# A change to a kernel

A Trainium2 kernel in Tile. Each change is traced through the code before it is run; then its result is given, and at the end why.

## The reference

~~~python
import numpy as np
import jax
import jax.numpy as jnp
def _softmax(x, axis=-1):
    return jax.nn.softmax(x, axis=axis)
def _gelu(x):
    return jax.nn.gelu(x, approximate=True)
def _silu(x):
    return jax.nn.silu(x)
def _sigmoid(x):
    return jax.nn.sigmoid(x)
def _layernorm(x, axis=-1, eps=1e-05):
    m = jnp.mean(x, axis=axis, keepdims=True)
    v = jnp.var(x, axis=axis, keepdims=True)
    return (x - m) / jnp.sqrt(v + eps)
def _scatter_add(tgt, idx, src, axis=0):
    return tgt.at[idx].add(src)
def _segment_sum(src, seg, n):
    return jax.ops.segment_sum(src, seg, n)
kernel_name = 'mk_macaron_d1_jaxref_r4_72aa84'
def setup_inputs(seed: int=0):
    np.random.seed(seed)
    _w = jnp.asarray
    def _L0_attn_setup():
        import jax, jax.numpy as jnp
        import numpy as np
        B, S, D = (2, 512, 512)
        N_HEADS, N_KV_HEADS = (16, 4)
        HEAD_DIM = D // N_HEADS
        def _apply_rope(xh, positions):
            Dh = xh.shape[-1]
            half = Dh // 2
            freqs = 1.0 / 10000.0 ** (jnp.arange(half, dtype=jnp.float32) / half)
            angles = positions[:, None].astype(jnp.float32) * freqs[None, :]
            cos, sin = (jnp.cos(angles), jnp.sin(angles))
            xp = xh.reshape(*xh.shape[:-1], half, 2)
            x0, x1 = (xp[..., 0], xp[..., 1])
            r0 = x0 * cos - x1 * sin
            r1 = x0 * sin + x1 * cos
            return jnp.stack([r0, r1], axis=-1).reshape(xh.shape)
        key = jax.random.key(seed)
        ks = jax.random.split(key, 5)
        x = jax.random.normal(ks[0], (B, S, D), dtype=jnp.float32)
        W_q = jax.random.normal(ks[1], (D, D), dtype=jnp.float32) * 0.02
        W_k = jax.random.normal(ks[2], (D, N_KV_HEADS * HEAD_DIM), dtype=jnp.float32) * 0.02
        W_v = jax.random.normal(ks[3], (D, N_KV_HEADS * HEAD_DIM), dtype=jnp.float32) * 0.02
        W_o = jax.random.normal(ks[4], (D, D), dtype=jnp.float32) * 0.02
        return {'x': x, 'W_q': W_q, 'W_k': W_k, 'W_v': W_v, 'W_o': W_o}
    _L0_attn_in = _L0_attn_setup()
    def _L0_ffn_setup():
        import jax, jax.numpy as jnp
        import numpy as np
        def _sparsify_2to4(h):
            B, S, I = h.shape
            g = h.reshape(B, S, I // 4, 4)
            a = jnp.abs(g)
            _, idx = jax.lax.top_k(a, 2)
            pos = jnp.arange(4)
            mask = (pos == idx[..., 0:1]) | (pos == idx[..., 1:2])
            return (g * mask.astype(g.dtype)).reshape(B, S, I)
        key = jax.random.key(seed)
        k1, k2, k3, k4 = jax.random.split(key, 4)
        B, S, H, I = (4, 512, 512, 2048)
        x = jax.random.normal(k1, (B, S, H), dtype=jnp.float32)
        w_gate = jax.random.normal(k2, (H, I), dtype=jnp.float32) / np.sqrt(H)
        w_up = jax.random.normal(k3, (H, I), dtype=jnp.float32) / np.sqrt(H)
        w_down = jax.random.normal(k4, (I, H), dtype=jnp.float32) / np.sqrt(I)
        return {'x': x, 'w_gate': w_gate, 'w_up': w_up, 'w_down': w_down}
    _L0_ffn_in = _L0_ffn_setup()
    _d = {'L0_attn_x': _L0_attn_in['x'], 'L0_attn_W_q': _L0_attn_in['W_q'], 'L0_attn_W_k': _L0_attn_in['W_k'], 'L0_attn_W_v': _L0_attn_in['W_v'], 'L0_attn_W_o': _L0_attn_in['W_o'], 'L0_ffn_w_gate': _L0_ffn_in['w_gate'], 'L0_ffn_w_up': _L0_ffn_in['w_up'], 'L0_ffn_w_down': _L0_ffn_in['w_down']}
    _x0 = _d['L0_attn_x']
    _d['L0_attn_x'] = jax.random.normal(jax.random.fold_in(jax.random.key(seed), 1), (8, 512, 512), dtype=_x0.dtype)
    del _x0
    return _d
def reference(L0_attn_x, L0_attn_W_q, L0_attn_W_k, L0_attn_W_v, L0_attn_W_o, L0_ffn_w_gate, L0_ffn_w_up, L0_ffn_w_down):
    def _L0_attn_ref(x, W_q, W_k, W_v, W_o):
        import jax, jax.numpy as jnp
        import numpy as np
        B, S, D = (2, 512, 512)
        N_HEADS, N_KV_HEADS = (16, 4)
        HEAD_DIM = D // N_HEADS
        def _apply_rope(xh, positions):
            Dh = xh.shape[-1]
            half = Dh // 2
            freqs = 1.0 / 10000.0 ** (jnp.arange(half, dtype=jnp.float32) / half)
            angles = positions[:, None].astype(jnp.float32) * freqs[None, :]
            cos, sin = (jnp.cos(angles), jnp.sin(angles))
            xp = xh.reshape(*xh.shape[:-1], half, 2)
            x0, x1 = (xp[..., 0], xp[..., 1])
            r0 = x0 * cos - x1 * sin
            r1 = x0 * sin + x1 * cos
            return jnp.stack([r0, r1], axis=-1).reshape(xh.shape)
        b, s, d = x.shape
        positions = jnp.arange(s)
        rep = N_HEADS // N_KV_HEADS
        Q = (x @ W_q).reshape(b, s, N_HEADS, HEAD_DIM).transpose(0, 2, 1, 3)
        K = (x @ W_k).reshape(b, s, N_KV_HEADS, HEAD_DIM).transpose(0, 2, 1, 3)
        V = (x @ W_v).reshape(b, s, N_KV_HEADS, HEAD_DIM).transpose(0, 2, 1, 3)
        Qr = _apply_rope(Q, positions)
        K_rep = jnp.tile(K, (1, rep, 1, 1))
        V_rep = jnp.tile(V, (1, rep, 1, 1))
        Kr = _apply_rope(K_rep, positions)
        scores = jnp.einsum('bhqd,bhkd->bhqk', Qr, Kr) / HEAD_DIM ** 0.5
        weights = jax.nn.softmax(scores, axis=-1)
        out = jnp.einsum('bhqk,bhkd->bhqd', weights, V_rep)
        out = out.transpose(0, 2, 1, 3).reshape(b, s, d)
        return out @ W_o
    def _L0_ffn_ref(x, w_gate, w_up, w_down):
        import jax, jax.numpy as jnp
        import numpy as np
        def _sparsify_2to4(h):
            B, S, I = h.shape
            g = h.reshape(B, S, I // 4, 4)
            a = jnp.abs(g)
            _, idx = jax.lax.top_k(a, 2)
            pos = jnp.arange(4)
            mask = (pos == idx[..., 0:1]) | (pos == idx[..., 1:2])
            return (g * mask.astype(g.dtype)).reshape(B, S, I)
        h = jax.nn.silu(jnp.einsum('bsh,hi->bsi', x, w_gate)) * jnp.einsum('bsh,hi->bsi', x, w_up)
        h_sparse = _sparsify_2to4(h)
        return jnp.einsum('bsi,ih->bsh', h_sparse, w_down)
    x = L0_attn_x
    x = x + 0.5 * _L0_ffn_ref(_layernorm(x, axis=-1), L0_ffn_w_gate, L0_ffn_w_up, L0_ffn_w_down)
    x = x + _L0_attn_ref(_layernorm(x, axis=-1), L0_attn_W_q, L0_attn_W_k, L0_attn_W_v, L0_attn_W_o)
    x = x + 0.5 * _L0_ffn_ref(_layernorm(x, axis=-1), L0_ffn_w_gate, L0_ffn_w_up, L0_ffn_w_down)
    return x
_drawn_inputs = setup_inputs
def setup_inputs(seed=0):
    import zlib
    import numpy as np
    out = dict(_drawn_inputs(seed))
    spreads = {}
    factors = {'L0_attn_W_q': 8.0, 'L0_attn_W_k': 8.0, 'L0_attn_W_v': 5.002, 'L0_attn_W_o': 5.093}
    for name, (base, spread) in spreads.items():
        noise = np.random.default_rng([zlib.crc32(name.encode()), seed]).standard_normal(out[name].shape)
        drawn = base * np.exp(spread * noise) if base else spread * noise
        out[name] = jnp.asarray(drawn.astype(out[name].dtype))
    for name, factor in factors.items():
        out[name] = (out[name] * factor).astype(out[name].dtype)
    return out
~~~

## The kernel

This version passes the check below. Lines that stand in the diff are not repeated here, as marked.

~~~python
import math
from contextlib import ExitStack
from functools import partial
import concourse.bass as bass
import concourse.tile as tile
from concourse import mybir
from concourse._compat import with_exitstack
from concourse.masks import make_identity
FP = mybir.dt.float32
BF = mybir.dt.bfloat16
AF = mybir.ActivationFunctionType
ALU = mybir.AluOpType
AX = mybir.AxisListType
PSUM = bass.MemoryType.PSUM
P = 128
N_HEADS, N_KV, HD = 16, 4, 32
EPS = 1e-5
SWAP = [i ^ 1 for i in range(32)]
@with_exitstack
def macaron_block(
    ctx: ExitStack,
    tc: tile.TileContext,
    x: bass.AP,
    w_gate: bass.AP,
    w_up: bass.AP,
    w_down: bass.AP,
    w_q: bass.AP,
    w_k: bass.AP,
    w_v: bass.AP,
    w_o: bass.AP,
    rope: bass.AP,
    out: bass.AP,
):
    nc = tc.nc
    B, S, D = x.shape
    ND = D // P
    NT = S // P
    NCH = w_gate.shape[0]
    KV = N_KV * HD
    HALF = S // 2
    const = ctx.enter_context(tc.tile_pool(name="const", bufs=1))
    dram = ctx.enter_context(tc.tile_pool(name="dram", bufs=1, space=bass.MemoryType.DRAM))
    xp = ctx.enter_context(tc.tile_pool(name="xp", bufs=1))
    xtp = ctx.enter_context(tc.tile_pool(name="xtp", bufs=2))
    hp = ctx.enter_context(tc.tile_pool(name="hp", bufs=3))
    ep = ctx.enter_context(tc.tile_pool(name="ep", bufs=2))
    wdp = ctx.enter_context(tc.tile_pool(name="wdp", bufs=3))
    sp = ctx.enter_context(tc.tile_pool(name="sp", bufs=1))
# ... lines 49 to 69 stand in the diff
        tokens.append([x[b], *between, out[b]])
    def load_x(b, i):
        xb = xp.tile([P, NT, D], FP, tag="x", name="x")
        for t in range(NT):
            nc.sync.dma_start(out=xb[:, t, :], in_=tokens[b][i][t * P : (t + 1) * P, :])
        return xb
    xs = {(0, 0): load_x(0, 0)}
    wg, wu = [], []
    for c in range(NCH):
        g = [const.tile([P, ND, P], FP, name=f"wg_{c}_{r}") for r in range(4)]
        u = [const.tile([P, ND, P], FP, name=f"wu_{c}_{r}") for r in range(4)]
        for r in range(4):
            nc.sync.dma_start(out=g[r], in_=w_gate[c, r])
# ... lines 83 to 121 stand in the diff
                nc.gpsimd.tensor_tensor(q, r0, r0, ALU.mult)
# ... lines 123 to 159 stand in the diff
                    nc.gpsimd.tensor_tensor(sums[:, 2], h11, h12, ALU.add)
                else:
                    nc.gpsimd.tensor_tensor(sums[:, 1], h21, h22, ALU.add)
# ... lines 163 to 170 stand in the diff
        ("11", "12-22", ((0, 1, 1), (1, 1, 1))),
        ("11+12", "22", ((0, 0, -1), (0, 1, 1))),
        ("22", "21-11", ((0, 0, 1), (1, 0, 1))),
        ("21+22", "11", ((1, 0, 1), (1, 1, -1))),
        ("11+22", "11+22", ((0, 0, 1), (1, 1, 1))),
# ... lines 176 to 193 stand in the diff
            yield 1
    def down_weights(g, name):
        w = wdp.tile([P, 4, HD2], FP, tag="wd", name="wd")
        if (g, name) in combined:
            nc.sync.dma_start(out=w, in_=combined[g, name])
        else:
            i = int(name[0]) - 1
            for q in range(2):
                nc.sync.dma_start(
                    out=w[:, 2 * q : 2 * q + 2, :], in_=w_down[2 * g + q][:, i::2, i * HD2 : (i + 1) * HD2]
                )
        return w
    def ffn(b, final, last):
        xT = normed[b, final]["xT"]
        done = tokens[b][3 if final else 1]
        def store(xb, ts):
            for t in ts:
                nc.sync.dma_start(out=done[t * P : (t + 1) * P, :], in_=xb[:, t, :])
        def products(hs, g):
            operands = []
            def load():
                if len(operands) < len(PRODUCTS):
                    operands.append(down_weights(g, PRODUCTS[len(operands)][1]))
            def product(i):
                name, _, quarters = PRODUCTS[i]
                y = ps_mm.tile([P, 2, HD2], FP, tag="mm", name="y")
                for t in range(2):
                    for n in range(4):
                        h, e = hs[n // 2]
                        if name in ("11+22", "21+22", "11+12"):
                            part = e[:, ("11+22", "21+22", "11+12").index(name), n % 2, :]
                        else:
                            row, col = int(name[0]) - 1, int(name[1]) - 1
                            part = h[:, 2 * (n % 2) + col, row * HALF : (row + 1) * HALF]
                        nc.tensor.matmul(
                            out=y[:, t, :],
                            lhsT=part[:, t * P : (t + 1) * P],
                            rhs=operands[i][:, n, :],
                            start=(n == 0),
                            stop=(n == 3),
                        )
                load()
                xb = xs[b, final]
                for half, side, sign in quarters:
                    to = xb[:, 2 * half : 2 * half + 2, side * HD2 : (side + 1) * HD2]
                    nc.vector.scalar_tensor_tensor(to, y, 0.5 * sign, to, ALU.mult, ALU.add)
                if g == NCH // 2 - 1 and i >= 5:
# ... lines 241 to 247 stand in the diff
            for r in range(4):
                nc.tensor.matmul(
                    out=y, lhsT=h[:, r, t * P : (t + 1) * P], rhs=w[:, r, :], start=(r == 0), stop=(r == 3)
                )
            nc.vector.scalar_tensor_tensor(xb[:, t, :], y, 0.5, xb[:, t, :], ALU.mult, ALU.add)
            if c == NCH - 1:
                store(xb, (t,))
        def hidden(h, c, r, cols):
            n = cols.stop - cols.start
            gate = ps_mm.tile([P, n], FP, tag="mm", name="gate")
            up = ps_mm.tile([P, n], FP, tag="mm", name="up")
            for ps, w in ((gate, wg[c][r]), (up, wu[c][r])):
                for k in range(ND):
                    nc.tensor.matmul(
                        out=ps, lhsT=w[:, k, :], rhs=xT[:, k, cols], start=(k == 0), stop=(k == ND - 1)
                    )
                if ps is gate:
                    nc.scalar.activation(h[:, r, cols], gate, AF.Silu)
                else:
                    nc.vector.tensor_tensor(h[:, r, cols], h[:, r, cols], up, ALU.mult)
                yield n / S
        hs = []
        for c in range(NCH):
            plain = last and c >= NCH - 2
            parts = 2 if last and c == NCH - 1 else 1
            h = hp.tile([P, 4, S], FP, tag="h", name="h")
            if plain:
                w = pp.tile([P, 4, D], FP, tag="p", name="wd_plain")
                nc.sync.dma_start(out=w, in_=w_down[c])
                e = None
            else:
                e = ep.tile([P, 3, 2, HALF], FP, tag="e", name="e")
# ... lines 280 to 315 stand in the diff
            nc.sync.dma_start(
                out=wa[:, :, at : at + src.shape[1]], in_=src.rearrange("(c p) n -> p c n", p=P)
            )
# ... lines 319 to 325 stand in the diff
        v = qkvp.tile([P, NT, KV], FP, tag="v", name="v")
        def projected(dst, at, scale):
            ps = ps_mm.tile([P, S], FP, tag="mm", name="proj")
            for k in range(ND):
# ... lines 330 to 341 stand in the diff
                nc.tensor.matmul(
                    out=vps[:, t, :],
                    lhsT=xT[:, k, t * P : (t + 1) * P],
                    rhs=wa[:, k, D + KV : D + 2 * KV],
                    start=(k == 0),
# ... lines 347 to 354 stand in the diff
                nc.tensor.matmul(
# ... lines 356 to 371 stand in the diff
            for kv, rows in enumerate(heads):
                nc.tensor.matmul(
                    out=st[:, kv, :], lhsT=kT[rows, t * P : (t + 1) * P], rhs=qT[rows, c, :], start=True, stop=False
                )
            for kv in range(N_KV):
# ... lines 377 to 440 stand in the diff
                    out=y, lhsT=qT[:, k, t * P : (t + 1) * P], rhs=wo[:, k, :D], start=(k == 0), stop=(k == ND - 1)
# ... lines 442 to 494 stand in the diff
    half = HD // 2
    freqs = np.float32(1.0) / np.float32(10000.0) ** (np.arange(half, dtype=np.float32) / np.float32(half))
    angles = np.arange(seq, dtype=np.float32)[None, :] * np.repeat(freqs, 2)[:, None]
    sign = np.where(np.arange(HD) % 2 == 0, np.float32(-1), np.float32(1))[:, None]
    tables = np.stack([np.cos(angles), sign * np.sin(angles)])
    return np.ascontiguousarray(np.tile(tables, (1, P // HD, 1)).astype(np.float32))
def kernel(**inputs):
    import numpy as np
    import concourse.bacc as bacc
    from concourse.bass_utils import run_bass_kernel_spmd
    def given(name):
        return np.asarray(inputs[name])
    x = given("L0_attn_x")
    B, S, D = x.shape
    def by_groups(w):
        ff = w.shape[1]
        w = w.reshape(D // P, P, ff // (4 * P), P, 4)
        return w.transpose(2, 4, 1, 0, 3)
    w_down = given("L0_ffn_w_down")
    laid_out = {
        "x": x,
        "w_gate": by_groups(given("L0_ffn_w_gate")),
        "w_up": by_groups(given("L0_ffn_w_up")),
        "w_down": w_down.reshape(w_down.shape[0] // (4 * P), P, 4, D),
        "w_q": given("L0_attn_W_q"),
        "w_k": given("L0_attn_W_k"),
        "w_v": given("L0_attn_W_v"),
        "w_o": given("L0_attn_W_o"),
        "rope": _rope_tables(S),
    }
    nc = bacc.Bacc("TRN2", target_bir_lowering=False, num_devices=1)
    arrays, args = {}, []
    for name, a in laid_out.items():
        a = np.ascontiguousarray(a)
        arrays[f"in_{name}"] = a
        args.append(nc.dram_tensor(f"in_{name}", a.shape, mybir.dt.from_np(a.dtype), kind="ExternalInput").ap())
    args.append(nc.dram_tensor("out_0", (B, S, D), FP, kind="ExternalOutput").ap())
    with tile.TileContext(nc) as tc:
        macaron_block(tc, *args)
    r = run_bass_kernel_spmd(nc, [arrays], core_ids=[0])
    return r.results[0]["out_0"]
~~~

## The check

Each version is built for the chip and then run in the instruction-level simulator with its race detector on. The run must end, and the outputs must be finite and agree with the reference within bounds. A version can fail by a data race, a semaphore race, a deadlock, NaN or inf, wrong values, a read of memory that it has not written, or a refusal by the build. The simulator fills memory that was never written with NaN and refuses most reads of bytes that still belong to an earlier tile. Tile gives a tile its slot at its first write; tiles of one tag take their slots in the order in which the code first writes them, while other ready work may be reordered; a deadlock over slots is found when the kernel is built.

## Change 1, to the kernel above

~~~diff
--- before.py
+++ after.py
@@ -49,21 +49,13 @@
     wap = ctx.enter_context(tc.tile_pool(name="wap", bufs=1))
     qkvp = ctx.enter_context(tc.tile_pool(name="qkvp", bufs=1))
     pp = ctx.enter_context(tc.tile_pool(name="pp", bufs=2))
-    work = ctx.enter_context(tc.tile_pool(name="work", bufs=4))
-    small = ctx.enter_context(tc.tile_pool(name="small", bufs=3))
+    xnp = ctx.enter_context(tc.tile_pool(name="xnp", bufs=4))
+    work = ctx.enter_context(tc.tile_pool(name="work", bufs=2))
+    small = ctx.enter_context(tc.tile_pool(name="small", bufs=4))
     ps_mm = ctx.enter_context(tc.tile_pool(name="ps_mm", bufs=3, space=PSUM))
     ps_sc = ctx.enter_context(tc.tile_pool(name="ps_sc", bufs=1, space=PSUM))
     ps_acc = ctx.enter_context(tc.tile_pool(name="ps_acc", bufs=1, space=PSUM))
-    ident = const.tile([P, P], FP, name="ident")
-    make_identity(nc, ident)
-    identb = const.tile([P, P], BF, name="identb")
-    nc.vector.tensor_copy(identb, ident)
-    ones = const.tile([P, P], BF, name="ones")
-    nc.vector.memset(ones, 1.0)
-    ones32 = const.tile([P, HD], FP, name="ones32")
-    nc.vector.memset(ones32, 1.0)
-    minus_half = const.tile([P, 1], FP, name="minus_half")
-    nc.vector.memset(minus_half, -0.5)
+    ctx.enter_context(tc.manual_schedule())
     tokens = []
     for b in range(B):
         between = [dram.tile([S, D], FP, name=f"x{i}_{b}") for i in (1, 2)]
@@ -83,39 +75,41 @@
             nc.sync.dma_start(out=u[r], in_=w_up[c, r])
         wg.append(g)
         wu.append(u)
-    pieces = []
-    for i in range(2):
-        z = const.tile([P, NT, N_KV, HD], BF, name=f"z_{i}")
-        nc.vector.memset(z, 0.0)
-        pieces.append(z)
-    n_copies = [0]
-    def evacuate(dst, src):
-        n_copies[0] += 1
-        if n_copies[0] % 2:
-            nc.scalar.copy(dst, src)
-        else:
-            nc.vector.tensor_copy(dst, src)
+    ident = const.tile([P, P], FP, name="ident")
+    make_identity(nc, ident)
+    minus_half = const.tile([P, 1], FP, name="minus_half")
+    nc.vector.memset(minus_half, -0.5)
+    ones = const.tile([P, P], BF, name="ones")
+    nc.vector.memset(ones, 1.0)
+    ones32 = const.tile([P, HD], FP, name="ones32")
+    nc.vector.memset(ones32, 1.0)
+    dummy = const.tile([P, 1], FP, name="dummy")
+    nc.vector.memset(dummy, 0.0)
+    z = const.tile([P, NT, N_KV, HD], BF, name="z")
+    nc.vector.memset(z, 0.0)
+    identb = const.tile([P, P], BF, name="identb")
+    def function(f):
+        nc.scalar.activation(dummy, dummy, f)
     def transposed(parts):
         kind = parts[0].dtype
         tr = ps_mm.tile([P, 4, P], kind, tag="mm", name="tr")
         for c, part in enumerate(parts):
             nc.tensor.transpose(tr[:, c, :], part, ident if kind == FP else identb)
         return tr
-    def layernorm_t(xb, got, src=None):
+    def layernorm_t(got, tag, src=None, xb=None):
         got["xT"] = xT = xtp.tile([P, ND, S], FP, tag="xT", name="xT")
+        xn, scale, shift = [], [], []
         for t in range(NT):
-            xn = work.tile([P, D], FP, tag="w", name="xn")
+            xn.append(xnp.tile([P, D], FP, tag=tag, name="xn"))
             if xb is None:
-                nc.sync.dma_start(out=xn, in_=src[t * P : (t + 1) * P, :])
-                xt = xn
-            else:
-                xt = xb[:, t, :]
+                nc.sync.dma_start(out=xn[t], in_=src[t * P : (t + 1) * P, :])
+        def moments(t):
             st = small.tile([P, 6], FP, tag="st", name="st")
-            nc.vector.bn_stats(out=st, in_=xt)
+            nc.vector.bn_stats(out=st, in_=xn[t] if xb is None else xb[:, t, :])
             mv = small.tile([P, 2], FP, tag="mv", name="mv")
             nc.vector.bn_aggr(out=mv, in_=st)
-            rs = small.tile([P, 3], FP, tag="rs", name="rs")
-            va, r0, q = rs[:, 0:1], rs[:, 1:2], rs[:, 2:3]
+            rs = small.tile([P, 4], FP, tag="rs", name="rs")
+            va, r0, q, nb = rs[:, 0:1], rs[:, 1:2], rs[:, 2:3], rs[:, 3:4]
             nc.gpsimd.tensor_scalar(va, mv[:, 1:2], EPS, None, ALU.add)
             nc.gpsimd.tensor_tensor(r0, va, minus_half, ALU.pow)
             for _ in range(2):
@@ -123,37 +117,80 @@
                 nc.gpsimd.tensor_tensor(q, q, va, ALU.mult)
                 nc.gpsimd.tensor_scalar(q, q, -0.5, 1.5, ALU.mult, ALU.add)
                 nc.gpsimd.tensor_tensor(r0, r0, q, ALU.mult)
-            nc.vector.tensor_scalar(xn, xt, mv[:, 0:1], r0, ALU.subtract, ALU.mult)
-            yield 1
-            tr = transposed([xn[:, c * P : (c + 1) * P] for c in range(ND)])
-            evacuate(xT[:, :, t * P : (t + 1) * P], tr)
-            yield 1
+            nc.gpsimd.tensor_tensor(nb, mv[:, 0:1], r0, ALU.mult)
+            nc.gpsimd.tensor_scalar(nb, nb, -1.0, None, ALU.mult)
+            scale.append(r0)
+            shift.append(nb)
+        def normalise(t):
+            nc.scalar.activation(
+                xn[t], xn[t] if xb is None else xb[:, t, :], AF.Identity, bias=shift[t], scale=scale[t]
+            )
+        def turn(t):
+            tr = transposed([xn[t][:, c * P : (c + 1) * P] for c in range(ND)])
+            if t % 2 and xb is not None:
+                nc.vector.tensor_copy(xT[:, :, t * P : (t + 1) * P], tr)
+            else:
+                nc.scalar.copy(xT[:, :, t * P : (t + 1) * P], tr)
+        if xb is None:
+            yield 2
+            yield 2
+            for pair in range(3):
+                if pair:
+                    normalise(2 * pair - 2)
+                    normalise(2 * pair - 1)
+                if pair < 2:
+                    moments(2 * pair)
+                    moments(2 * pair + 1)
+                yield 1
+                if pair:
+                    turn(2 * pair - 2)
+                    turn(2 * pair - 1)
+                    if pair == 2:
+                        yield 2
+        else:
+            for t in range(NT):
+                moments(t)
+            for t in range(NT):
+                normalise(t)
+                turn(t)
+    thin = {"steps": iter(()), "halves": 2}
     def keep_two_of_four(h, sums=None, halves=(0, 1)):
+        thin["halves"] = halves[0]
+        def magnitudes(half):
+            a = sp.tile([P, 4, HALF], FP, tag="a", name="a")
+            nc.scalar.activation(a, h[:, :, half * HALF : (half + 1) * HALF], AF.Abs)
+            return a
+        a = magnitudes(halves[0])
         for half in halves:
-            cols = slice(half * HALF, (half + 1) * HALF)
-            hh = h[:, :, cols]
-            a = sp.tile([P, 4, HALF], FP, tag="a", name="a")
-            nc.scalar.activation(a, hh, AF.Abs)
+            hh = h[:, :, half * HALF : (half + 1) * HALF]
+            yield
             m = sp.tile([P, 8, HALF], BF, tag="m", name="m")
             g01, g23, g02, g13, g03, g12, s0, s1 = (m[:, i, :] for i in range(8))
             nc.vector.tensor_tensor(m[:, 0:2, :], a[:, 0:4:2, :], a[:, 1:4:2, :], ALU.is_ge)
+            yield
             nc.vector.tensor_tensor(m[:, 2:4, :], a[:, 0:2, :], a[:, 2:4, :], ALU.is_ge)
+            yield
             nc.vector.tensor_tensor(g03, a[:, 0, :], a[:, 3, :], ALU.is_ge)
             nc.vector.tensor_tensor(g12, a[:, 1, :], a[:, 2, :], ALU.is_ge)
+            if half != halves[-1]:
+                a = magnitudes(half + 1)
             yield
             nc.vector.tensor_tensor(s0, g01, g02, ALU.add)
+            nc.vector.tensor_tensor(s1, g12, g13, ALU.add)
             nc.vector.tensor_tensor(s0, s0, g03, ALU.add)
-            nc.vector.tensor_tensor(s1, g12, g13, ALU.add)
             nc.vector.tensor_tensor(s1, s1, g01, ALU.subtract)
+            yield
             nc.vector.tensor_tensor(g02, g02, g12, ALU.add)
+            nc.vector.tensor_tensor(g03, g03, g13, ALU.add)
             nc.vector.tensor_tensor(g02, g23, g02, ALU.subtract)
-            nc.vector.tensor_tensor(g03, g03, g13, ALU.add)
             nc.vector.tensor_tensor(g03, g03, g23, ALU.add)
             yield
             for r, (s, op, n) in enumerate(
                 ((s0, ALU.is_ge, 2.0), (s1, ALU.is_ge, 1.0), (g02, ALU.is_ge, 0.0), (g03, ALU.is_le, 1.0))
             ):
                 nc.vector.scalar_tensor_tensor(hh[:, r, :], s, n, hh[:, r, :], op, ALU.mult)
+                if r == 1:
+                    yield
             if sums is not None:
                 (h11, h21), (h12, h22) = ([h[:, i::2, :HALF], h[:, i::2, HALF:]] for i in range(2))
                 if half == 0:
@@ -163,8 +200,13 @@
                     nc.gpsimd.tensor_tensor(sums[:, 0], h11, h22, ALU.add)
                     nc.gpsimd.tensor_tensor(h12, h12, h22, ALU.subtract)
                     nc.gpsimd.tensor_tensor(h21, h21, h11, ALU.subtract)
-            yield
-    sparsity = [iter(())]
+            thin["halves"] = half + 1
+    def advance(steps):
+        for _ in range(steps):
+            next(thin["steps"], None)
+    def need(halves):
+        while thin["halves"] < halves and next(thin["steps"], "end") != "end":
+            pass
     owed = []
     HD2 = D // 2
     PRODUCTS = (
@@ -176,18 +218,21 @@
         ("12-22", "21+22", ((0, 0, 1),)),
         ("21-11", "11+12", ((1, 1, 1),)),
     )
+    SUMS = ("11+22", "12-22", "21-11", "11+12", "21+22")
     combined = {
         (g, name): dram.tile([P, 4, HD2], FP, name=f"wd_{g}_{i}")
         for g in range(NCH // 2)
-        for i, name in enumerate(("11+22", "12-22", "21-11", "11+12", "21+22"))
+        for i, name in enumerate(SUMS)
     }
     def combine_down():
         for c in range(NCH):
             raw = pp.tile([P, 4, D], FP, tag="p", name="raw")
             nc.sync.dma_start(out=raw, in_=w_down[c])
+            yield 2
+            yield 2
             quarter = {f"{i + 1}{j + 1}": raw[:, i::2, j * HD2 : (j + 1) * HD2] for i in range(2) for j in range(2)}
             sums = wap.tile([P, 6, 2, HD2], FP, tag="wa", name="sums")
-            for i, name in enumerate(("11+22", "12-22", "21-11", "11+12", "21+22")):
+            for i, name in enumerate(SUMS):
                 op = ALU.add if name[2] == "+" else ALU.subtract
                 nc.vector.tensor_tensor(sums[:, i], quarter[name[:2]], quarter[name[3:]], op)
                 nc.sync.dma_start(out=combined[c // 2, name][:, c % 2 * 2 : c % 2 * 2 + 2, :], in_=sums[:, i])
@@ -241,7 +286,7 @@
                     store(xb, (0, 1) if i == 5 else (2, 3))
             for _ in range(3):
                 load()
-            return [partial(product, i) for i in range(len(PRODUCTS))]
+            return [(1 if i < 2 else 2, partial(product, i)) for i in range(len(PRODUCTS))]
         def down(h, w, c, t):
             xb = xs[b, final]
             y = ps_mm.tile([P, D], FP, tag="mm", name="y")
@@ -280,36 +325,25 @@
             for part in range(parts):
                 cols = slice(part * S // parts, (part + 1) * S // parts)
                 for r in range(4):
-                    for groups in hidden(h, c, r, cols):
-                        yield groups
-                        next(sparsity[0], None)
-                    if c % 2 == 0:
-                        n = 0 if r == 0 else 2
-                    elif part == 0 and r == 0:
-                        n = 1
-                    else:
-                        n = 2 if part == parts - 1 and r in (1, 2) else 0
-                    for y in owed[:n]:
-                        y()
-                        yield 1
-                    del owed[:n]
-                    if c == 1 and r == 1 and (b, final) not in xs:
-                        xs[b, final] = load_x(b, 2 if final else 0)
-                for _ in sparsity[0]:
-                    pass
-                sparsity[0] = keep_two_of_four(h, e, range(part * 2 // parts, (part + 1) * 2 // parts))
-                next(sparsity[0])
+                    yield from hidden(h, c, r, cols)
+                    if part == parts - 1:
+                        n = (0, 2, 2, 3)[r] if c % 2 == 0 else (0, 2, 2, 0)[r]
+                        for halves, y in owed[:n]:
+                            need(halves)
+                            y()
+                            yield 1
+                        del owed[:n]
+                if c == 0 and (b, final) not in xs:
+                    xs[b, final] = load_x(b, 2 if final else 0)
+                advance(20)
+                thin["steps"] = keep_two_of_four(h, e, range(part * 2 // parts, (part + 1) * 2 // parts))
+                advance(1)
             hs.append((h, e))
             if plain:
-                owed.extend(partial(down, h, w, c, t) for t in range(NT))
+                owed.extend((1 + t // 2, partial(down, h, w, c, t)) for t in range(NT))
             elif c % 2:
                 owed.extend(products(hs[-2:], c // 2))
-    def rotated(dst, ps, scale, cs):
-        sw = work.tile([P, S], FP, tag="w", name="sw")
-        nc.vector.stream_shuffle(sw, ps, SWAP)
-        nc.vector.scalar_tensor_tensor(dst, ps, scale, cs[:, 0, :], ALU.mult, ALU.mult)
-        nc.vector.scalar_tensor_tensor(sw, sw, scale, cs[:, 1, :], ALU.mult, ALU.mult)
-        nc.vector.tensor_tensor(dst, dst, sw, ALU.add)
+    heads = [slice(kv * HD, (kv + 1) * HD) for kv in range(N_KV)]
     def attention(b):
         wa = wap.tile([P, ND, D + 2 * KV], FP, tag="wa", name="wqkv")
         for src, at in ((w_k, D), (w_q, 0), (w_v, D + KV)):
@@ -319,7 +353,7 @@
         cs = pp.tile([P, 4, S], FP, tag="p", name="cs")
         nc.sync.dma_start(out=cs[:, :2, :], in_=rope.rearrange("a p s -> p a s"))
         got = {}
-        yield from layernorm_t(None, got, tokens[b][1])
+        yield from layernorm_t(got, "xa", tokens[b][1])
         xT = got["xT"]
         qT = qkvp.tile([P, ND, S], FP, tag="qT", name="qT")
         kT = qkvp.tile([P, S], FP, tag="kT", name="kT")
@@ -330,12 +364,16 @@
                 nc.tensor.matmul(
                     out=ps, lhsT=wa[:, k, at : at + P], rhs=xT[:, k, :], start=(k == 0), stop=(k == ND - 1)
                 )
-            rotated(dst, ps, scale, cs)
+            sw = work.tile([P, S], FP, tag="w", name="sw")
+            nc.vector.stream_shuffle(sw, ps, SWAP)
+            nc.vector.scalar_tensor_tensor(dst, ps, scale, cs[:, 0, :], ALU.mult, ALU.mult)
+            nc.vector.scalar_tensor_tensor(sw, sw, scale, cs[:, 1, :], ALU.mult, ALU.mult)
+            nc.vector.tensor_tensor(dst, dst, sw, ALU.add)
         projected(kT, D, 1.0)
-        yield 2
         for c in range(ND):
             projected(qT[:, c, :], c * P, 1.0 / math.sqrt(HD))
-            yield 2
+            if c % 2 == 0:
+                yield 1
         vps = ps_mm.tile([P, NT, KV], FP, tag="mm", name="vps")
         for t in range(NT):
             for k in range(ND):
@@ -347,8 +385,9 @@
                     stop=(k == ND - 1),
                 )
         nc.scalar.copy(v, vps)
-        yield 2
-        heads = [slice(kv * HD, (kv + 1) * HD) for kv in range(N_KV)]
+        wo = wap.tile([P, ND, D + 2 * KV], FP, tag="wa", name="wo")
+        nc.sync.dma_start(out=wo[:, :, :D], in_=w_o.rearrange("(c p) n -> p c n", p=P))
+        yield 1
         def scores(c, t, nm):
             sc = ps_sc.tile([P, N_KV, S], FP, tag="sc", name="sc")
             for kv, rows in enumerate(heads):
@@ -356,16 +395,15 @@
                     out=sc[:, kv, :], lhsT=qT[rows, c, t * P : (t + 1) * P], rhs=kT[rows, :], start=True, stop=True
                 )
             nc.vector.tensor_reduce(nm[:, t, :], sc, AX.X, ALU.max, negate=True)
-        def in_pieces(c, nm):
-            z = pieces[c % 2]
+        def in_pieces(nm):
             nc.vector.tensor_copy(z[:, :, :, 0], nm)
             for i in (1, 2):
                 nc.vector.tensor_tensor(nm, nm, z[:, :, :, i - 1], ALU.subtract)
                 nc.vector.tensor_copy(z[:, :, :, i], nm)
-        def pieces_by_row(c):
-            tr = transposed([pieces[c % 2][:, t, :, :].rearrange("p h d -> p (h d)") for t in range(NT)])
-            mT = small.tile([P, S], BF, tag="mT", name="mT", bufs=2)
-            evacuate(mT, tr.rearrange("p t q -> p (t q)"))
+        def pieces_by_row():
+            tr = transposed([z[:, t, :, :].rearrange("p h d -> p (h d)") for t in range(NT)])
+            mT = small.tile([P, S], BF, tag="mT", name="mT", bufs=1)
+            nc.scalar.copy(mT, tr.rearrange("p t q -> p (t q)"))
             return mT
         def exponentials(c, t, mT):
             st = ps_sc.tile([P, N_KV, S], FP, tag="sc", name="st")
@@ -377,64 +415,67 @@
                 rows = slice(kv * HD, kv * HD + 3)
                 nc.tensor.matmul(out=st[:, kv, :], lhsT=ones[rows, :], rhs=mT[rows, :], start=False, stop=True)
             p = pp.tile([P, N_KV, S], FP, tag="p", name="p")
+            function(AF.Exp)
             nc.scalar.activation(p, st, AF.Exp)
+            function(AF.Silu)
             return p
-        def weighted(t, ops, p, before):
+        def weighted(t, ops, p):
             for kv, rows in enumerate(heads):
                 nc.tensor.matmul(
                     out=ops[rows, :], lhsT=v[:, t, rows], rhs=p[:, kv, :], start=(t == 0), stop=(t == NT - 1)
                 )
+        def summed(p, before):
             if before is not None:
-                nc.gpsimd.tensor_tensor(p, p, before, ALU.add)
+                nc.vector.tensor_tensor(p, p, before, ALU.add)
         def divided(c, ops, p):
             den = ps_mm.tile([P, S], FP, tag="mm", name="den")
             for kv, rows in enumerate(heads):
                 nc.tensor.matmul(out=den[rows, :], lhsT=ones32, rhs=p[:, kv, :], start=True, stop=True)
             rT = work.tile([P, S], FP, tag="w", name="rT")
-            nc.vector.reciprocal(rT, den)
+            nc.scalar.activation(rT, den, AF.Ln)
+            nc.scalar.activation(rT, rT, AF.Exp, scale=-1.0)
+            function(AF.Silu)
             nc.vector.tensor_tensor(qT[:, c, :], ops, rT, ALU.mult)
         def maxima():
             return small.tile([P, NT, N_KV], FP, tag="nm", name="nm")
         nm = maxima()
         for t in range(NT):
             scores(0, t, nm)
-            yield 4
-        in_pieces(0, nm)
-        yield 4
-        mT = pieces_by_row(0)
+            yield 1
+        in_pieces(nm)
+        yield 1
         last = None
         for c in range(ND):
-            ops = None
+            mT = pieces_by_row()
             nm = maxima()
             p = before = None
             for t in range(NT):
-                if t == 1 and last is not None:
-                    divided(*last)
-                    last = None
                 if t:
                     if t == 1:
                         ops = ps_acc.tile([P, S], FP, tag="acc", name="ops")
-                    weighted(t - 1, ops, p, before)
+                    weighted(t - 1, ops, p)
                 if c + 1 < ND:
                     scores(c + 1, t, nm)
-                yield 4
+                if t:
+                    summed(p, before)
+                elif last is not None:
+                    divided(*last)
+                yield 0 if t else 1
                 before, p = p, exponentials(c, t, mT)
-                yield 4
-            weighted(NT - 1, ops, p, before)
+                yield 2
+            weighted(NT - 1, ops, p)
             if c + 1 < ND:
-                in_pieces(c + 1, nm)
-                yield 4
-                mT = pieces_by_row(c + 1)
-            else:
-                yield 4
+                in_pieces(nm)
+            summed(p, before)
             last = (c, ops, p)
-        yield 4
+            yield 0
+        xts = []
+        for t in range(NT):
+            xts.append(xnp.tile([P, D], FP, tag="xa", name="xt"))
+            nc.sync.dma_start(out=xts[t], in_=tokens[b][1][t * P : (t + 1) * P, :])
         divided(*last)
-        wo = wap.tile([P, ND, D + 2 * KV], FP, tag="wa", name="wo")
-        nc.sync.dma_start(out=wo[:, :, :D], in_=w_o.rearrange("(c p) n -> p c n", p=P))
-        for t in range(NT):
-            xt = work.tile([P, D], FP, tag="w", name="xt")
-            nc.sync.dma_start(out=xt, in_=tokens[b][1][t * P : (t + 1) * P, :])
+        yield 2
+        for t, xt in enumerate(xts):
             y = ps_mm.tile([P, D], FP, tag="mm", name="y")
             for k in range(ND):
                 nc.tensor.matmul(
@@ -442,53 +483,53 @@
                 )
             nc.vector.tensor_tensor(xt, y, xt, ALU.add)
             nc.sync.dma_start(out=tokens[b][2][t * P : (t + 1) * P, :], in_=xt)
-            yield 2
+            if t % 2:
+                yield 1
     normed = {(b, i): {} for b in range(B) for i in range(2)}
     blocks = [(0, 0), (1, 0)]
     for b in range(2, B):
         blocks += [(b, 0), (b - 2, 1)]
     blocks += [(B - 2, 1), (B - 1, 1)]
     WIDTH = 8 * NCH + 7 * NCH // 2
-    ATTENTION = 2 * NT + 2 * (ND + 2) + 4 * NT + 4 + ND * (8 * NT + 4) + 4 + 2 * NT
-    def normalised(b, i):
-        return layernorm_t(None, normed[b, i], tokens[b][2 * i])
+    NORM = 6
+    ATTENTION = NORM + 3 + NT + 1 + ND * (2 * NT + 1) + 1 + 2
     def place(b, i):
         return WIDTH * blocks.index((b, i))
-    sides = []
+    sides = [(9, 25, 3 * NCH, combine_down)]
     for b, i in blocks[1:]:
-        sides.append((place(b, i) - 11, place(b, i) - 2, 2 * NT, partial(normalised, b, i)))
+        sides.append((place(b, i) - 12, place(b, i) - 2, NORM, partial(layernorm_t, normed[b, i], "xf", tokens[b][2 * i])))
     at = 0
     for b in range(B):
-        left = place(B - 1, 1) - 12 - at
-        first = max(at, place(b, 0) + WIDTH + 19)
+        left = place(B - 1, 1) - 13 - at
+        first = max(at, place(b, 0) + WIDTH + 17)
         if first % WIDTH > 26:
             first += WIDTH - first % WIDTH
-        last = min(place(b, 1) - 12, max(at + left / (B - b), first + 1.4 * WIDTH))
+        last = min(place(b, 1) - 13, max(at + left / (B - b), first + 1.4 * WIDTH))
+        assert last - first > ATTENTION
         sides.append((first, last, ATTENTION, partial(attention, b)))
         at = last
-    sides.append((8, 30, NCH, combine_down))
     sides.sort(key=lambda s: s[0])
-    for _ in layernorm_t(xs[0, 0], normed[0, 0]):
+    for _ in layernorm_t(normed[0, 0], "xf", xb=xs[0, 0]):
         pass
+    nc.scalar.copy(identb, ident)
     n, running = 7.0, []
     for b, i in blocks:
         for groups in ffn(b, i, (b, i) == blocks[-1]):
             n += groups
             while sides and sides[0][0] <= n:
-                first, last, weight, stage = sides.pop(0)
-                running.append([first, last, weight, stage(), 0.0])
+                first, last, steps, stage = sides.pop(0)
+                running.append([first, last, steps, stage(), 0])
+            steps = 2
             for side in list(running):
-                first, last, weight, stage, done = side
-                due = weight * min(1.0, (n - first) / (last - first))
-                while side[4] < due:
-                    step = next(stage, None)
-                    if step is None:
+                if side[4] < side[2] * min(1.0, (n - side[0]) / (side[1] - side[0])):
+                    side[4] += 1
+                    steps = min(steps, next(side[3]))
+                    if side[4] == side[2]:
+                        assert next(side[3], None) is None
                         running.remove(side)
-                        break
-                    side[4] += step
-    for i, y in enumerate(owed):
-        for _ in sparsity[0] if i == 2 else ():
-            pass
+            advance(steps)
+    for halves, y in owed:
+        need(halves)
         y()
 def _rope_tables(seq):
     import numpy as np
~~~

### Trace

1. The hunks in order.
 - Pools: `xnp` (bufs=4) is added, `work` goes 4→2, `small` 3→4, and `tc.manual_schedule()` is entered.
 - Constants: one `z` replaces two `pieces`; `dummy` [P,1] is new; `identb` is written later, by a scalar copy; `function(f)` runs an ACTIVATE on `dummy`.
 - `layernorm_t`: tags "xa"/"xf", ScalarE normalisation, `rs` widened to 4 columns.
 - `keep_two_of_four`: more yields, and `a` for the next half issued early; `advance`/`need` gate the owed products.
 - `combine_down`: two more yields per trip.
 - `ffn`: new owed counts, and `load_x` moves to the end of c=0.
 - Attention: fewer yields, early `wo`, `mT` bufs=1, `summed` on VectorE, Ln/Exp in `divided`, `function(AF.Exp)`/`function(AF.Silu)`.
 - Driver: new places, step counts and asserts.

2. Space, in bytes per partition.
 - Weights 32×2048=65536; other constants 512+32+256+128+32+1024+256=2240.
 - `xp` 8192, `xtp` 16384, `hp` 24576, `ep` 12288, `wdp` 12288, `sp` 8192, `wap` 12288, `qkvp` 12288 (qT, kT, v), `pp` 16384, `xnp` 2×4×2048=16384, `work` 4096.
 - `small`: 128+128+128+256+1024=1664.
 - The sum is 212800. The Trainium skill (SBUF) gives about 208 KiB usable, 212992. It fits, barely. PSUM is 3+4+1=8 banks.

3. Do the step counts meet `assert next(side[3], None) is None`?
 - Norm: 2 yields, one per pair (3), one at the end, so 6=NORM.
 - Attention: 6; then c=0, c=2 and the one after `wo` give 3; scores 4; pieces 1; 4×(8+1)=36; after `divided` 1; t=1 and t=3 give 2. That is 53, as ATTENTION.
 - Combine: 3 per c, 12. All agree.

4. Places, with NCH=4, WIDTH=46, B=8. The attention spans are: 63–125, 138–203.9, 203.9–282.7, 282.7–361.6, 368–440.4, 460–524.4, 524.4–600.7, 615–677. The shortest is 62, so `last - first > ATTENTION` holds. One step per group keeps up because 53/62<1.

5. Could an attention read `tokens[b][1]` early? Block b's last products run by place+WIDTH+15, and attention starts at +17 or later. The final norm reads `tokens[b][2]` from place-12, while attention is complete before last+1≤place-12. Closed.

6. `xtp` has two slots and three users. Could a next-block xT need the slot before `vps`, the attention's last read of its own, is issued? `vps` is in step 9, reached after 8×span/53. The latest case is span 78.9 from offset 19.9, so offset 31.8. The next norm starts at offset 34. No cycle; the start at 440.4 has offset 26.4>26 and moves to 460.

7. `rs` must live from `moments` to `normalise`. The xb path holds four. Each other path holds two, because `normalise(2 * pair - 2)` precedes the next `moments`. Two such paths hold four; bufs=4 suffices.

8. Combined weights: `products(hs[-2:], 0)` loads at n=23. Combine step 6, which ends w_down group 1, comes near n=16. All 12 steps are issued by n=25, before the load for g=1 at n=46. Writes precede reads.

9. Owed work: c even takes 2+2+3=7, so all seven products are gone before `load_x` takes the one "x" slot, and before h of the next odd c needs a third slot. `need(1)` for "11" and "11+12": both use tokens 0:256 only, and `sums[:, 2]` is written in half 0. `need(2)` precedes "22" onward, hence follows the in-place h12 and h21. In the last block with two parts, `need(2)` on a one-half generator leaves at "end". It cannot spin.

10. `sp` bufs=1: `magnitudes(half + 1)` is written after `g03` and `g12`, the last readers of `a`. It reads columns that the current masks do not touch. `advance(20)` exceeds the 14 yields.

11. Attention slots in order:
 - `pp`: p0, p1, then `summed(p1, p0)` frees p0 before p2 is written. `divided(*last)` is issued before the next c's p0.
 - `ps_acc`: previous ops is read by `divided` at t=0, and the new ops is written at t=1.
 - `z` is rewritten only after `pieces_by_row` of the previous c; `mT` after the last `exponentials`.
 - `wo` takes the "wa" slot after the `vps` matmuls, its predecessor's last readers.
 - `summed` on VectorE has two SBUF inputs, both starting at partition 0.
 - `identb` is written before the first attention.

12. The reciprocal becomes `Ln` and then `Exp` with scale -1. den is a sum of 512 exponentials with the row maximum subtracted, so it is between about 1 and 512. exp(-ln den) stays finite, and its error is far below what attention needs.

13. `function(f)` is `nc.scalar.activation(dummy, dummy, f)`. Is its value bounded? It is in place, and nothing resets `dummy` after `nc.vector.memset(dummy, 0.0)`. The Trainium skill (ScalarE) gives `func(scale*in+bias)`; no scale or bias is given here. By hand, for each `exponentials`, Exp then Silu:
 - call 1: exp(0)=1, silu=0.731
 - call 2: exp=2.08, silu=1.85
 - call 3: exp=6.33, silu=6.32
 - call 4: exp=557, silu=557
 - `divided` of c=0 adds one Silu: 557
 - call 5 (c=1, t=0): exp(557), above fp32's limit near exp(88.7), gives inf.
 The remaining 11 calls of the first attention and all later ones start from a non-finite value.

14. Does inf reach `out`? No printed line reads `dummy` except `function`, so the output data is independent of it. But the inf is an instruction's result in the simulated run, and it arises on every schedule because the chain is in place on one engine. Whether it stops the run depends on the finiteness check covering intermediate writes.

15. Weighing. Slot order, step counts, first writes, space and the token hand-offs all close. The one certain abnormality is the feedback through `dummy`, overflowing at the fifth `exponentials` of the first attention. If only outputs were examined the version would pass; with inf on the way examined, it fails there. The forecast is a non-finite value, met in the first attention at c=1, t=0.

Verdict before the run: it produces NaN or inf (chance of passing: 35 in 100).

### Result

The version produced NaN or inf.

~~~text
NonfiniteError: dt.float32@dummy_203_set:[[1, 128], [1, 1]]_acted has 128 nonfinite elements, 100%
~~~

## Trying a fix

Step 13 found this fault. The message's `dummy_203` is the `dummy` tile: its `[1, 128]` counts 128 partitions with one element each, all nonfinite. A repair must stop `function` feeding its result back; the constant `minus_half` as input does that and needs no space.

~~~diff
--- before.py
+++ after.py
@@ -90,5 +90,5 @@
     identb = const.tile([P, P], BF, name="identb")
     def function(f):
-        nc.scalar.activation(dummy, dummy, f)
+        nc.scalar.activation(dummy, minus_half, f)
     def transposed(parts):
         kind = parts[0].dtype
~~~

Every call now starts from -0.5, so Exp gives about 0.607 and Silu about -0.189, both finite however often `function` runs. `minus_half` is written before any call and only read afterwards, and the space total is unchanged. The call positions stay, so the function switches the change wanted remain. The remaining risk is a race or a wrong value later in the run, hidden because the first run stopped in the attention work. Chance of passing: 87 in 100.

The patched version passed the check.

The finite check passes with the call reading `minus_half`, so the feedback was the whole failure that this check saw; the patched version was not run on a chip. It cures the fault: no result returns as input. It adds no wait on another engine's repeated work and keeps every function switch. `nc.vector.memset(dummy, 0.0)` is now read by nothing printed and could go, which no run tested.

## Why change 1 failed

The deciding rule comes from the run: a nonfinite result of an ACTIVATE fails this check even where no output uses it. An ACTIVATE in place, repeated without a reset, iterates its functions. Before the change there was no `dummy`, and each `Exp` acted on scores with the maximum subtracted. No printed line feeds `dummy` into data, so a chip's output would likely be unharmed.

The trace in hindsight. The forecast was right. Step 13 decided it, by carrying `dummy` through the calls to an overflow; that the fifth Exp was the reporting call is likely, since the message gives no count. The result settles the doubt left in step 14, whether the check looks at intermediate writes: for the result of an ACTIVATE it does. The patched version keeps the remaining changed lines and passed, which agrees with the closures in steps 2 to 12: the layout fits, though a pass does not prove the exact total of 212800 bytes, and the assert confirms the 53 steps of ATTENTION. Step 12's remark on error size was a judgement, not a computation. One clause of step 9 is false: `hp` has three slots, the even c's h takes the third, and the next odd c's h needs a slot that the finished products held. The conclusion stands, since all seven products are issued before it. Step 8's "w_down group 1" is loosely named: combine step 6 ends `w_down[1]`, which completes g=0.

To carry over. When a change adds throwaway activations whose value nobody needs, check whether input and output are the same bytes, and if so iterate the functions over all calls: an activation result that overflows fails this check even when no output reads it.
